# A change to a kernel

A Trainium2 kernel in raw Bass. Each change is traced through the code before it is run; then its result is given, and at the end why.

## The inputs

From the reference program:

~~~python
kernel_name = 'mk_conv_preact_d4_conv_nhwc768_r4_536b5c'
~~~

The reference program's inputs, by name, type and shape:

~~~text
x: float32 [1, 16, 16, 192]
L0_conv_qkv_w: float32 [192, 576]
L0_conv_qkv_b: float32 [576]
L0_conv_proj_w: float32 [192, 192]
L0_conv_proj_b: float32 [192]
L0_conv_rel_pos_h: float32 [31, 16]
L0_conv_rel_pos_w: float32 [31, 16]
L1_conv_wq: float32 [192, 192]
L1_conv_bq: float32 [192]
L1_conv_wk: float32 [192, 192]
L1_conv_bk: float32 [192]
L1_conv_wv: float32 [192, 192]
L1_conv_bv: float32 [192]
L1_conv_wo: float32 [192, 192]
L1_conv_bo: float32 [192]
L1_conv_attn_biases: float32 [12, 2]
L1_conv_ln1_g: float32 [192]
L1_conv_ln1_b: float32 [192]
L1_conv_ln3_g: float32 [192]
L1_conv_ln3_b: float32 [192]
L1_conv_w1: float32 [192, 768]
L1_conv_b1: float32 [768]
L1_conv_w2: float32 [768, 192]
L1_conv_b2: float32 [192]
L2_conv_registers: float32 [16, 192]
L2_conv_qkv_w: float32 [576, 192]
L2_conv_qkv_b: float32 [576]
L2_conv_out_w: float32 [192, 192]
L2_conv_out_b: float32 [192]
L3_conv_qkv_w: float32 [576, 192]
L3_conv_qkv_b: float32 [576]
L3_conv_proj_w: float32 [192, 192]
L3_conv_proj_b: float32 [192]
L3_conv_rel_pos_h: float32 [63, 16]
L3_conv_rel_pos_w: float32 [63, 16]
~~~

## The kernel

This version passes the check below. Parts that the changes do not touch are left out, as marked.

~~~python
from contextlib import ExitStack
import numpy as np
import concourse.bass as bass
from concourse import mybir
from concourse.alu_op_type import AluOpType as ALU
ACT = mybir.ActivationFunctionType
AX = mybir.AxisListType
F32 = mybir.dt.float32
F32R = mybir.dt.float32r
BF16 = mybir.dt.bfloat16
SIDE = 16
T = SIDE * SIDE
C = 192
CC = 96
NC = C // CC
HD = 16
NH = C // HD
HPC = CC // HD
P = 128
NG = 3
GH = 4
NPR = 6
DMA_WARM = (2, 3, 0, 2)
TURNS = ((0,), (1,), (2, 3), (4, 5), (6, 7), (8, 9, 10, 11))
COPIES = ((0,), (1,), (2, 3), (4, 5), (6, 7), (8, 9), (10, 11))
TURN_OF = {h: t for t, heads in enumerate(TURNS) for h in heads}
COPY_OF = {h: c for c, heads in enumerate(COPIES) for h in heads}
REG_SLOTS = (2, 6, 10)
AFTER_MAXIMA = (8, 9)
COPIED_AFTER = {1: 2, 2: 3, 4: 4, 6: 5, 7: 6}
NREG = 16
FF = 768
FM = FF // P
KEY0 = NREG
REG1 = KEY0 + T
KW = REG1 + 32
REACH = (SIDE // 2 + 3) * SIDE
WINDOW = NREG + REACH
GN_GROUP = C // 32
GN_EPS = 1e-5
LN_EPS = 1e-5
NREL = 2 * SIDE - 1
QK_SCALE = HD ** -0.5
MASKED = -2.0 ** 100
LAYERS = 4
REL_LAYERS = (0, 3)
TURNED = HD // 2 * HPC
KEYS_AT = 64
PACKED = KEYS_AT + TURNED
Q2 = NG * P
BLOCKS = 7
FREE = P - BLOCKS * HD
Q_HIGH, Q_LOW, Q_AGAIN, ROW_HIGH, COL_HIGH, ROW_LOW, COL_LOW = range(BLOCKS)
VEC = {name: 2 * n for n, name in enumerate(
    [f"bk{l}" for l in range(LAYERS)] + ["bkp"]
    + [f"{v}{l}" for l in range(LAYERS) for v in ("bq", "bo")] + ["bqp", "ln1g", "ln1b", "ln3g", "ln3b", "b2"])}
HOT_HALF = NH // 2
SCALED = ("w0", "w2", "w1", "wp", "w3")
def build(nc, a, out):
    with ExitStack() as ctx:
        def sb(name, shape, dt=F32):
            return ctx.enter_context(nc.sbuf_tensor(name, shape, dt))
        def key_column(l):
            return Q2 if l in REL_LAYERS else C
        def rows_of(stack, block, first=0, last=T):
            return stack[FREE + block:P:BLOCKS, :, first:last]
        def ps(name, shape):
            return ctx.enter_context(nc.psum_tensor(name, shape, F32))
        X = sb("X", [CC, NC, T])
        XN = sb("XN", [CC, NC, T])
        FL = sb("FL", [CC, NC, T])
        DV = sb("DV", [CC, NC, T])
        SQ = sb("SQ", [CC, NC, T])
        EPS = sb("EPS", [P, 1])
        ONES = sb("ONES", [1, P])
        VE = sb("VE", [P, 2])
        Y0 = sb("Y0", [P, 2])
        YN = sb("YN", [P, 2])
        QF = sb("QF", [CC, NC, T])
        KF = sb("KF", [CC, NC, T])
        QH = sb("QH", [CC, NC, T], F32R)
        QL = sb("QL", [CC, NC, T], F32R)
        KH = sb("KH", [CC, NC, T], F32R)
        KL = sb("KL", [CC, NC, T], F32R)
        QHL = sb("QHL", [P, NG, T], F32R)
        RF = {part: sb(f"RF{part}", [TURNED, NC, T]) for part in "qk"}
        RH = sb("RH", [P, NG, T], F32R)
        RL = sb("RL", [P, NG, T], F32R)
        QS = [sb(f"QS{i}", [P, NH, T], F32R) for i in range(2)]
        KS = sb("KS", [P, NH, KW], F32R)
        VX = sb("VX", [P, 2, NH, 32])
        VR = sb("VR", [P, NH, 32])
        PR = sb("PR", [P, NPR, 2 * T])
        PG = [sb(f"PG{i}", [P, T]) for i in range(2)]
        NM = sb("NM", [P, len(TURNS), 2, P], F32R)
        TURNED_U = sb("TURNED_U", [P, T // 32, 32])
        TURNED_O = sb("TURNED_O", [P, T // 32, 32])
        RD = sb("RD", [P, T // 32, 1])
        O = [sb(f"O{i}", [P, T]) for i in range(NG)]
        SUMS = sb("SUMS", [CC, NC, 2])
        SQUARED = sb("SQUARED", [CC, NC, T])
        GM = sb("GM", [CC, NC, 2])
        GT = sb("GT", [CC, 6, NC])
        WQKV = [sb(f"WQKV{l}", [CC, NC, key_column(l) + 2 * C]) for l in range(LAYERS)]
        WP = sb("WP", [CC, NC, NC * PACKED])
        WO = [sb(f"WO{l}", [P, NG, C]) for l in range(LAYERS)]
        VB = sb("VB", [1, LAYERS, C])
# ... lines 108 to 110 left out
        VECS = sb("VECS", [PACKED, 2 * len(VEC)])
        QBIAS = sb("QBIAS", [P, len(REL_LAYERS), NG])
        RELT = sb("RELT", [P, 4, GH * 32])
        RELH = sb("RELH", [P, 4, GH * 32], F32R)
        RELL = sb("RELL", [P, 4, GH * 32], F32R)
        ROPE = sb("ROPE", [PACKED, 2, T])
        GAVG = sb("GAVG", [CC, CC])
        ONESC = sb("ONESC", [CC, CC])
        HOT = sb("HOT", [P, T])
        PCOL = sb("PCOL", [P, 3])
        ABT = sb("ABT", [P, 2, NH])
        ABH = sb("ABH", [P, 2, NH], F32R)
        ABL = sb("ABL", [P, 2, NH])
        ABS = sb("ABS", [P, 3, NH])
        REGT = sb("REGT", [CC, NC, P])
        KRF = sb("KRF", [CC, NC, NREG])
        KRH = sb("KRH", [CC, NC, NREG], F32R)
        KRL = sb("KRL", [CC, NC, NREG], F32R)
        VRB = sb("VRB", [P, C])
        WARM = sb("WARM", [P, 512], BF16)
        IDF = sb("IDF", [P, P])
        IDR = sb("IDR", [P, P], F32R)
        RINGS = [[ps(f"RING{r}{i}", [P, 512]) for i in range(2)] for r in range(2)]
        PA = ps("PA", [P, 512])
        PB = ps("PB", [P, 512])
        PC = [ps(f"PC{i}", [P, 512]) for i in range(2)]
        def hidden(m):
            return PR[:, m // 2, m % 2 * T:(m % 2 + 1) * T]
        RING_OF = {"q": 1, "w": 1, "vr": 1, "r": 1, "e": 1, "f": 1}
        MAXIMA = [PB, RINGS[0][1], RINGS[0][0]]
        def ring_order(l):
            found = [("q", l, 0), ("w", l, 0)] if l in REL_LAYERS else []
            found += [("vr", 1, 0)] if l == 1 else []
            for h in range(NH):
                if l == 2 and h in REG_SLOTS:
                    found.append(("r", l, h // GH))
                if h not in AFTER_MAXIMA:
                    found.append(("e", l, h))
            if l == 1:
                found += [("f", l, m) for m in range(FM // 2)]
            return found
        def readers(kind, l, i):
            return {"e": [("probs", i + 1)], "r": [("reg probs", i + 1)],
                    "f": [("hid", 2 * i + 2)], "q": [("ql", NG)], "w": [("rel l", 4)], "vr": [("vr", 1)]}[kind]
        uses = [[], []]
        for l in range(LAYERS):
            for use in ring_order(l):
                uses[RING_OF[use[0]]].append(use)
        number = {use: n for ring in uses for n, use in enumerate(ring)}
        def rel_bank(l, w, b):
            if w == 0:
                return PC[b]
            return slot("w", l, 0) if b else PA
        def rel_psum(l, w, b):
            terms = rel_bank(l, w, b)[0:64, 0:NG * P]
            if w == 0:
                return terms.rearrange("p (r g c) -> p g r c", r=SIDE // 2, g=NG)
            return terms.rearrange("p (c g r) -> p g r c", c=SIDE // 2, g=NG)
        def q_psum(l, g):
            return PA[:, g * T:(g + 1) * T] if g < 2 else slot("q", l, 0)[:, 0:T]
        def chunk_psum(part, l, i):
            bank = PA if part == "q" else PB
            if l not in REL_LAYERS:
                return (PC[part == "k"] if i else bank)[0:CC, 0:T]
            return bank[0:CC, i * T:(i + 1) * T]
        def swapped_rows(part):
            return slice(KEYS_AT, PACKED) if part == "k" else slice(0, TURNED)
        def swapped_psum(i):
            return (PC[0] if i else PA)[0:PACKED, T:2 * T]
        def rel_part(tile, w, b):
            if w == 0:
                return tile[0:64, :, :].rearrange("p g (b r c) -> p b g r c", b=2, r=SIDE // 2)[:, b]
            return tile[64:128, :, :].rearrange("p g (r b c) -> p b g r c", r=SIDE, b=2)[:, b]
        def reach(l, k):
            if l != 2:
                return slice(0, T)
            return slice(T - REACH, T) if k else slice(0, REACH)
        def half(tile, l, k):
            n = REACH if l == 2 else T
            return tile[:, k * n:(k + 1) * n]
        def turn_bank(t):
            return PC[1] if t in (1, 3) else PA
        def exponents(l, h):
            return RINGS[0][h % 2] if h in AFTER_MAXIMA else slot("e", l, h)
        def slot(*use):
            return RINGS[RING_OF[use[0]]][number[use] % 2]
# ... lines 197 to 211 left out
        signals |= {"q psum": {0: NG, 1: NC, 2: NC, 3: NG}, "k psum": {0: 1, 1: NC, 2: NC, 3: 1},
                    "turned": {1: 4 * NC}, "qf": {1: NC}, "kf": {1: NC},
                    "qh": {0: NG, 1: NC, 2: NC, 3: NG}, "ql": {0: NG, 1: NC, 2: NC, 3: NG},
                    "q stack": {l: (7 if l in REL_LAYERS else 3) * 16 for l in range(LAYERS)}, "later heads": {l: 4 * 16 for l in (1, 2)}, "later keys": {l: 2 * 16 for l in (1, 2)}}
        signals |= {"x": {l: 3 * NC if l == 1 else NC for l in range(LAYERS)}, "sums": {0: 1}}
        signals |= {name: {l: count for l in REL_LAYERS} for name, count in {
            "rel psum": 4, "rel h": 4, "rel l": 4, "second heads": 4 * 16, "third heads": 4 * 16,
            "second queries": 3 * 16, "third queries": 3 * 16}.items()}
        signals |= {name: {t: count for t in (1, 3)} for name, count in {
            "ln mean": 1, "dev": 2, "sq": 2, "ln var psum": 1, "ln ve": 1, "ln ln": 1, "ln y0": 1, "ln yn": 1, "ln spread": 1, "ln t": 2, "ni": 2}.items()}
        signals |= {name: {2: NG} for name in ("reg psum", "reg probs")}
        signals |= {name: {1: 0} for name in ("kr f", "vr", "hid")}
        names += [name for name in signals if name not in names]
        sems = {name: ctx.enter_context(nc.semaphore(name.replace(" ", "_"))) for name in names}
        def sem(name):
            return sems[name]
        def upto(name, l, count):
            return sems[name], sum(c for k, c in signals[name].items() if k < l) + count
        def loaded(eng, *what):
            for name in what:
                eng.wait_ge(sem(f"{name} loaded"), 16)
        def vec(name, i, rows=slice(0, CC)):
            return VECS[rows, VEC[name] + i:VEC[name] + i + 1]
        block = ctx.enter_context(nc.Block())
        @block.sync
        def _(sync):
            def load(wanted):
                for name, tile, src in wanted:
                    dst = tile[:, :, :] if len(tile.shape) == 3 else tile[:, :]
                    sync.dma_start(dst, a[src]).then_inc(sem(f"{name} loaded"), 16)
            load(loads)
            for l in range(LAYERS):
                def move(signal, stack, src, done, count=None):
                    sync.wait_ge(*upto(signal, l, count or signals[signal][l]))
                    sync.dma_start(stack.bitcast(F32), src.bitcast(F32)).then_inc(sem(done), 16)
                queries = QS[l % 2]
                if l == 1:
                    sync.wait_ge(sem("ab rows"), NH)
                if l not in REL_LAYERS:
# ... lines 251 to 256 left out
                    continue
                def move_group(signal, block, src, g, count):
                    move(signal, rows_of(queries, block)[:, g * GH:(g + 1) * GH], src[:, g, :],
                         ("q stack", "second heads", "third heads")[g], count)
                def high_queries(g):
                    for block in (Q_AGAIN, Q_HIGH):
                        move_group("qh", block, QHL[0:64], g, g + 1)
                def low_queries(g):
                    move_group("ql", Q_LOW, QHL[64:128], g, g + 1)
# ... lines 266 to 269 left out
                for block in (Q_HIGH, Q_LOW):
                    move("kh", rows_of(KS, block, KEY0, REG1), KH[:, :, :], "k stack")
                move("kl", rows_of(KS, Q_AGAIN, KEY0, REG1), KL[:, :, :], "k stack")
                for g in range(NG):
                    for w in range(2):
                        for name, block, src in (("rel h", ROW_HIGH, RH), ("rel l", ROW_LOW, RL)):
                            move_group(name, block + w, src[64 * w:64 * w + 64], g, 2 * w + 2)
                if l == 0:
                    sync.wait_ge(*upto("third heads", 0, 4 * 16))
                    load(later_loads)
            sync.wait_ge(*upto("x", 3, 1))
            sync.dma_start(out[:, 0, :], X[:, 0, :]).then_inc(sem("stored"), 16)
            sync.wait_ge(sem("stored"), 32)
# ... lines 283 to 302 left out
            def scale_keys(name, w, first=C):
                loaded(pool, name)
                g.tensor_scalar(w[:, :, first:first + C], w[:, :, first:first + C], QK_SCALE, None, ALU.mult)\
                    .then_inc(sem("k scaled"), 1)
                pool.wait_ge(sem("k scaled"), 2 + SCALED.index(name))
# ... lines 308 to 315 left out
            def move_later_keys(l):
                pool.wait_ge(*upto("kh", l, NC))
                for block in (Q_HIGH, Q_LOW):
                    pool.dma_start(rows_of(KS, block, KEY0, REG1)[:, HPC:NH].bitcast(F32), KH[:, 1, :].bitcast(F32))\
                        .then_inc(sem("later keys"), 16)
# ... lines 321 to 368 left out
                    g.tensor_tensor(QL[:, 1, :], QF[:, 1, :], QH[:, 1, :].bitcast(F32), ALU.subtract).then_inc(sem("ql"), 1)
                    move_later_keys(1)
        @block.scalar
        def _(act):
            n = [0]
            def link(ins):
                n[0] += 1
                ins.then_inc(sem("act chain"), 1)
                act.wait_ge(sem("act chain"), n[0])
            A = nc.scalar.activation
            def rel_parts():
                loaded(act, "relt")
                A(RELH[:, :, :], RELT[:, :, :], ACT.Copy).then_inc(sem("rel hi"), 1)
            def hot_rows():
                loaded(act, "hot")
                A(KS[:, 0:HOT_HALF, KEY0:REG1], HOT[:, None, :].to_broadcast([P, HOT_HALF, T]), ACT.Copy)\
                    .then_inc(sem("hot rows"), 1)
            def register_keys():
                act.wait_ge(sem("kr psum"), 1)
                for i in range(NC):
                    A(KRF[:, i, :], RINGS[0][1][0:CC, i * NREG:(i + 1) * NREG], ACT.Identity,
                      bias=vec("bk2", i)).then_inc(sem("kr f"), 1)
            def squares(l):
                if l == 0:
                    loaded(act, "x")
                for i in range(NC):
                    if l:
                        act.wait_ge(*upto("x", l - 1, signals["x"][l - 1] - NC + i + 1))
                    A(SQUARED[:, i, :], X[:, i, :], ACT.Square, accum_out=SUMS[:, i, 1:2]).then_inc(sem("squares"), 1)
            def rsqrt_gn(l):
                act.wait_ge(*upto("ve", l, NC))
                if l == 0:
                    act.wait_ge(sem("eps"), 1)
                link(A(GT[:, 1, :], GT[:, 0, :], ACT.Ln, scale=-1.0, bias=EPS[0:CC, :]))
                A(GT[:, 2, :], GT[:, 1, :], ACT.Exp, scale=-0.5).then_inc(sem("y0"), 1)
            def layer_norm(t):
                for i in range(NC):
                    act.wait_ge(*upto("dev", t, i + 1))
                    A(SQ[:, i, :], DV[:, i, :], ACT.Square).then_inc(sem("sq"), 1)
                act.wait_ge(*upto("ln var psum", t, 1))
                A(Y0[:, :], PB[:, 0:2], ACT.Ln, bias=EPS[:, :]).then_inc(sem("ln ln"), 1)
                act.wait_ge(*upto("ln ln", t, 1))
                A(Y0[:, :], Y0[:, :], ACT.Exp, scale=-0.5).then_inc(sem("ln y0"), 1)
                g, b = ("ln1g", "ln1b") if t == 1 else ("ln3g", "ln3b")
                for i in range(NC):
                    act.wait_ge(*upto("ln t", t, i + 1))
                    A(XN[:, i, :], SQ[:, i, :], ACT.Identity, bias=vec(b, i), scale=vec(g, i))\
                        .then_inc(sem("ni"), 1)
            def k_high(l, i):
                act.wait_ge(*upto("k psum", l, i + 1 if l == 2 else 1))
                A(KH[:, i, :], chunk_psum("k", l, i), ACT.Identity, bias=vec(f"bk{l}", i)).then_inc(sem("kh"), 1)
            def move_keys(l):
                act.wait_ge(*upto("kh", l, 1))
                for block in (Q_HIGH, Q_LOW):
                    act.dma_start(rows_of(KS, block, KEY0, REG1)[:, 0:HPC].bitcast(F32), KH[:, 0, :].bitcast(F32))\
                        .then_inc(sem("k stack"), 16)
            def queries_keys(l):
                if l == 1:
                    for i in range(NC):
                        act.wait_ge(*upto("qf", 1, i + 1))
                        A(QH[:, i, :], QF[:, i, :], ACT.Copy).then_inc(sem("qh"), 1)
                        act.wait_ge(*upto("kf", 1, i + 1))
                        A(KH[:, i, :], KF[:, i, :], ACT.Copy).then_inc(sem("kh"), 1)
                        if i == 0:
                            move_keys(l)
                if l == 2:
                    for i in range(NC):
                        act.wait_ge(*upto("q psum", l, i + 1))
                        A(QH[:, i, :], chunk_psum("q", l, i), ACT.Identity, bias=vec("bq2", i))\
                            .then_inc(sem("qh"), 1)
                        k_high(l, i)
                        if i == 0:
                            move_keys(l)
                if l in REL_LAYERS:
                    if l == 0:
                        loaded(act, "qbias")
                    for g in range(NG):
                        act.wait_ge(*upto("q psum", l, max(g + 1, 2)))
                        A(QHL[:, g, :], q_psum(l, g), ACT.Identity, bias=QBIAS[:, REL_LAYERS.index(l), g:g + 1])\
                            .then_inc(sem("qh"), 1)
                if l in REL_LAYERS:
                    for i in range(NC):
                        k_high(l, i)
                    for w in range(2):
                        for b in range(2):
                            act.wait_ge(*upto("rel psum", l, 2 * w + b + 1))
                            A(rel_part(RH, w, b), rel_psum(l, w, b), ACT.Copy).then_inc(sem("rel h"), 1)
            def value_columns(l):
                act.wait_ge(*upto("v psum", l, 1))
                if l == 0:
                    act.wait_ge(sem("backgrounds"), 2)
                for c in range(2):
                    A(VX[:, c, :, 0:HD], RINGS[0][0][:, c * C:(c + 1) * C].rearrange("p (h d) -> p h d", h=NH),
                      ACT.Copy).then_inc(sem("v"), 1)
            def maxima(l, c):
                heads = COPIES[c]
                t = TURN_OF[heads[0]]
                act.wait_ge(*upto("mt psum", l, t + 1))
                A(QS[l % 2][0:GH, heads[0]:heads[-1] + 1, :], turn_bank(t)[0:GH, None, 0:T].to_broadcast([GH, len(heads), T]),
                  ACT.Copy).then_inc(sem("mt"), 1)
            def probs(l, h):
                act.wait_ge(*upto("scores", l, h + 1))
                if h >= NPR:
                    act.wait_ge(*upto("pv", l, h - NPR + 1))
                n = 2 * (REACH if l == 2 else T)
                A(PR[:, h % NPR, 0:n], exponents(l, h)[:, 0:n], ACT.Exp).then_inc(sem("probs"), 1)
            def reg_probs(l, g):
                act.wait_ge(*upto("reg psum", l, g + 1))
                if g >= 2:
                    act.wait_ge(*upto("pv", l, GH * (g - 1)))
                A(PG[g % 2][:, :], slot("r", l, g)[:, 0:T], ACT.Exp).then_inc(sem("reg probs"), 1)
            act.preload_act_table_set("natural_log_exp_and_others")
            for l in range(LAYERS):
                squares(l)
                rsqrt_gn(l)
                if l == 0:
                    hot_rows()
                    rel_parts()
                if l == 1:
                    register_keys()
                    act.wait_ge(sem("backgrounds"), 6)
                    layer_norm(1)
                queries_keys(l)
                value_columns(l)
                for c in range(2):
                    maxima(l, c)
                for h in range(NH):
                    if l == 2 and h in REG_SLOTS:
                        reg_probs(l, h // GH)
# ... lines 498 to 500 left out
                if l == 1:
# ... lines 502 to 504 left out
                    for m in range(FM):
                        act.wait_ge(sem("hid psum"), m // 2 + 1)
                        A(hidden(m), slot("f", 1, m // 2)[:, m % 2 * T:(m % 2 + 1) * T], ACT.Gelu, bias=B1[:, m:m + 1])\
                            .then_inc(sem("hid"), 1)
                    act.preload_act_table_set("natural_log_exp_and_others")
            act.wait_ge(*upto("x", 3, NC))
            act.dma_start(out[:, 1, :], X[:, 1, :]).then_inc(sem("stored"), 16)
        @block.vector
        def _(dve):
            n = [0]
            def link(ins):
                n[0] += 1
                ins.then_inc(sem("dve chain"), 1)
                dve.wait_ge(sem("dve chain"), n[0])
            V = nc.vector
            def selectors():
                dve.wait_ge(sem("ident"), 1)
                V.tensor_copy(IDR[:, :], IDF[:, :]).then_inc(sem("idr"), 1)
            def rel_parts():
                dve.wait_ge(sem("rel hi"), 1)
                V.tensor_tensor(RELL[:, :, :], RELT[:, :, :], RELH[:, :, :].bitcast(F32), ALU.subtract)\
                    .then_inc(sem("rel lo"), 1)
            def bias_cols():
                loaded(dve, "abt", "pcol")
                r = slice(0, P)
                link(V.tensor_copy(ABH[r], ABT[r]))
                link(V.tensor_tensor(ABL[r], ABT[r], ABH[r].bitcast(F32), ALU.subtract))
                link(V.tensor_scalar(ABS[r, 0:2], ABH[r].bitcast(F32), PCOL[r, 0:1], None, ALU.mult))
                link(V.scalar_tensor_tensor(out=ABS[r, 0:2], in0=ABL[r], scalar=PCOL[r, 1:2], in1=ABS[r, 0:2],
                                            op0=ALU.mult, op1=ALU.add))
                V.tensor_tensor(ABS[r, 2], ABS[r, 0], ABS[r, 1], ALU.subtract).then_inc(sem("ab cols"), 1)
            def group_norm(l, dst):
                if l == 0:
# ... lines 538 to 555 left out
            def layer_norm(t):
                dve.wait_ge(*upto("ln mean", t, 1))
                for i in range(NC):
                    V.tensor_tensor(DV[:, i, :], FL[:, i, :], PA[0:CC, 0:T], ALU.subtract)\
                        .then_inc(sem("dev"), 1)
                dve.wait_ge(*upto("ln ln", t, 1))
                V.tensor_scalar(VE[:, :], PB[:, 0:2], LN_EPS, None, ALU.add).then_inc(sem("ln ve"), 1)
                dve.wait_ge(*upto("ln ve", t, 1))
                dve.wait_ge(*upto("ln y0", t, 1))
                link(V.tensor_tensor(YN[:, :], Y0[:, :], Y0[:, :], ALU.mult))
                link(V.scalar_tensor_tensor(out=YN[:, :], in0=YN[:, :], scalar=-0.5, in1=VE[:, :],
                                            op0=ALU.mult, op1=ALU.mult))
                V.scalar_tensor_tensor(out=YN[:, :], in0=YN[:, :], scalar=1.5, in1=Y0[:, :],
                                       op0=ALU.add, op1=ALU.mult).then_inc(sem("ln yn"), 1)
                dve.wait_ge(*upto("ln spread", t, 1))
                for i in range(NC):
                    V.tensor_tensor(SQ[:, i, :], DV[:, i, :], PC[0][0:CC, 0:T], ALU.mult).then_inc(sem("ln t"), 1)
            def hi_lo(src, hi, lo, src_ready, hi_signal, hi_ready, lo_signal):
                dve.wait_ge(*src_ready)
                V.tensor_copy(hi, src).then_inc(sem(hi_signal), 1)
                dve.wait_ge(*hi_ready)
                V.tensor_tensor(lo, src, hi.bitcast(F32), ALU.subtract).then_inc(sem(lo_signal), 1)
            def rotated(part, i, dst, done):
                dve.wait_ge(*upto(f"{part} psum", 1, i + 1))
                V.scalar_tensor_tensor(out=dst[:, i, :], in0=chunk_psum(part, 1, i), scalar=vec(f"b{part}1", i),
                                       in1=ROPE[0:CC, 0, :], op0=ALU.add, op1=ALU.mult).then_inc(sem("turned"), 1)
                rows = swapped_rows(part)
                V.scalar_tensor_tensor(out=RF[part][:, i, :], in0=swapped_psum(i)[rows], scalar=vec(f"b{part}p", i, rows),
                                       in1=ROPE[rows, 1, :], op0=ALU.add, op1=ALU.mult).then_inc(sem("turned"), 1)
                if part == "k" or i == 0:
                    dve.wait_ge(sem("turned"), 4 * i + (4 if part == "k" else 2))
                    V.tensor_tensor(dst[0:TURNED, i, :], dst[0:TURNED, i, :], RF[part][:, i, :], ALU.add).then_inc(sem(done), 1)
            def rotated_low(part, i, src, hi, lo):
                dve.wait_ge(*upto(f"{part}h", 1, i + 1))
                V.tensor_tensor(lo[:, i, :], src[:, i, :], hi[:, i, :].bitcast(F32), ALU.subtract)\
                    .then_inc(sem(f"{part}l"), 1)
            def queries_keys(l):
                def low_part(lo, part, hi, bias, ready, done, i):
                    dve.wait_ge(*upto(ready, l, i + 1 if l == 2 else NC))
                    V.scalar_tensor_tensor(out=lo[:, i, :], in0=chunk_psum(part, l, i),
                                           scalar=vec(bias, i), in1=hi[:, i, :].bitcast(F32), op0=ALU.add,
                                           op1=ALU.subtract).then_inc(sem(done), 1)
                if l == 1:
                    loaded(dve, "rope")
                    for i in range(NC):
                        rotated("q", i, QF, "qf")
                        rotated("k", i, KF, "kf")
                        if i == 0:
                            dve.wait_ge(*upto("qf", 1, 1))
                            rotated_low("q", 0, QF, QH, QL)
                        rotated_low("k", i, KF, KH, KL)
                else:
                    if l == 2:
                        for i in range(NC):
                            low_part(QL, "q", QH, "bq2", "qh", "ql", i)
                            low_part(KL, "k", KH, "bk2", "kh", "kl", i)
                    else:
                        for g in range(NG):
                            dve.wait_ge(*upto("qh", l, max(g + 1, 2)))
                            V.scalar_tensor_tensor(out=QHL[64:128, g, :], in0=q_psum(l, g)[64:128],
                                                   scalar=QBIAS[64:128, REL_LAYERS.index(l), g:g + 1],
                                                   in1=QHL[64:128, g, :].bitcast(F32), op0=ALU.add, op1=ALU.subtract)\
                                .then_inc(sem("ql"), 1)
                        for i in range(NC):
                            low_part(KL, "k", KH, f"bk{l}", "kh", "kl", i)
                if l in REL_LAYERS:
                    for w in range(2):
                        for b in range(2):
                            dve.wait_ge(*upto("rel h", l, 2 * w + b + 1))
                            V.tensor_tensor(rel_part(RL, w, b), rel_psum(l, w, b), rel_part(RH, w, b).bitcast(F32),
                                            ALU.subtract).then_inc(sem("rel l"), 1)
            def maximum(l, h):
                dve.wait_ge(*upto("max psum", l, h + 1))
                n_keys = WINDOW if l == 2 else T
                V.tensor_reduce(NM[:, TURN_OF[h], :, h % GH],
                                MAXIMA[h % 3][:, 0:2 * n_keys].rearrange("p (q k) -> p q k", q=2),
                                AX.X, ALU.max, negate=True).then_inc(sem("max"), 1)
            def normalised(l, g):
                dve.wait_ge(*upto("pv", l, GH * (g + 1)))
                link(V.transpose(TURNED_U[:, :, :].rearrange("p b r -> p (b r)"), PC[g % 2][:, 0:T]))
                link(V.reciprocal(RD[:, :, :], TURNED_U[:, :, HD:HD + 1]))
                link(V.tensor_tensor(TURNED_O[:, :, :], TURNED_U[:, :, :], RD[:, :, :].to_broadcast([P, T // 32, 32]),
                                     ALU.mult))
                V.transpose(O[g][:, :], TURNED_O[:, :, :].rearrange("p b r -> p (b r)")).then_inc(sem("o"), 1)
            def hot_rows():
                loaded(dve, "hot")
                V.tensor_copy(KS[:, HOT_HALF:NH, KEY0:REG1], HOT[:, None, :].to_broadcast([P, NH - HOT_HALF, T]))\
                    .then_inc(sem("hot rows"), 1)
            def registers():
                hi_lo(KRF[:, :, :], KRH[:, :, :], KRL[:, :, :], (sem("kr f"), NC), "kr parts", (sem("kr parts"), 1),
                      "kr parts")
                dve.wait_ge(sem("vr psum"), 1)
                V.tensor_copy(VRB[:, :], slot("vr", 1, 0)[:, 0:C]).then_inc(sem("vr"), 1)
            def register_values():
                dve.wait_ge(sem("vr"), 1)
                dve.wait_ge(sem("backgrounds"), 6)
                loaded(dve, "pcol")
                for j in range(GH):
                    q = slice(32 * j, 32 * j + 32)
                    V.tensor_scalar(VR[q, j:NH:GH, 0:HD],
                                    VRB[q, :].rearrange("p (h d) -> p h d", h=NH)[:, j:NH:GH], PCOL[q, 2:3], None,
                                    ALU.mult).then_inc(sem("vr"), 1)
                    V.tensor_copy(VR[q, j:NH:GH, HD:32], PCOL[q, 2:3, None].to_broadcast([32, NG, HD]))\
                        .then_inc(sem("vr"), 1)
            selectors()
            loaded(dve, "x")
            for l in range(LAYERS):
                group_norm(l, FL if l == 1 else XN)
                if l == 0:
                    loaded(dve, "vecs")
                    hot_rows()
                    rel_parts()
                if l == 1:
                    registers()
                    layer_norm(1)
                queries_keys(l)
                if l == 0:
                    bias_cols()
                for h in range(NH):
                    maximum(l, h)
                for g in range(NG):
# ... lines 677 to 701 left out
        def _(pe):
            M = nc.tensor.matmul
            def keep_warm(bank, n):
                for _ in range(n):
                    M(bank, WARM[:, 0:P], WARM[:, :], start=True, stop=True)
            def take(*use):
                if number[use] >= 2:
                    former = uses[RING_OF[use[0]]][number[use] - 2]
                    for name, count in readers(*former):
                        pe.wait_ge(*upto(name, former[1], count))
                return slot(*use)
            def chunk_ready(ready, n_ready, k):
                pe.wait_ge(ready, n_ready - NC + k + 1)
            def project(dst, w, c0, ready, n_ready):
                for k in range(NC):
                    chunk_ready(ready, n_ready, k)
                    ins = M(dst, w[:, k, c0:c0 + CC], XN[:, k, :], start=(k == 0), stop=(k == NC - 1))
                return ins
            def relative(l, w):
# ... lines 721 to 726 left out
                for i in range(SIDE):
# ... lines 728 to 733 left out
                    if i % 8 == 7:
                        ins.then_inc(sem("rel psum"), 1)
            def value_chunk(l, c):
                s = RINGS[0][0][:, c * C:(c + 1) * C]
                for k in range(NC):
                    M(s, XN[:, k, c * P:(c + 1) * P], WQKV[l][:, k, key_column(l) + C:key_column(l) + 2 * C], start=(k == 0),
                      stop=False)
                ins = M(s, ONES[:, :], VB[0:1, l, :], start=False, stop=True)
                if c:
                    ins.then_inc(sem("v psum"), 1)
            def for_maxima(l, h):
# ... lines 745 to 749 left out
                if h == HPC and l not in REL_LAYERS:
                    pe.wait_ge(*upto("later heads", l, 4 * 16))
                    pe.wait_ge(*upto("later keys", l, 2 * 16))
                if h in (GH, 2 * GH) and l in REL_LAYERS:
                    which = "second" if h == GH else "third"
                    pe.wait_ge(*upto(f"{which} heads", l, 4 * 16))
                    pe.wait_ge(*upto(f"{which} queries", l, 3 * 16))
                for q in range(2):
# ... lines 758 to 765 left out
            def turn_maxima(l, t):
                pe.wait_ge(*upto("max", l, TURNS[t][-1] + 1))
                if t == 0:
                    pe.wait_ge(sem("idr"), 1)
                if t == 1 and l not in REL_LAYERS:
                    pe.wait_ge(*upto("kl", l, NC))
                if t >= 2:
                    former = TURNS[t - 1 if t == len(TURNS) - 1 else t - 2]
                    pe.wait_ge(*upto("mt", l, COPY_OF[former[-1]] + 1))
                for q in range(2):
                    ins = M(turn_bank(t)[:, q * P:(q + 1) * P], NM[:, t, q, :], IDR[:, :], start=True, stop=True)
                ins.then_inc(sem("mt psum"), 1)
            def reg_scores(l, g):
                s = take("r", l, g)
                pe.wait_ge(*upto("mt", l, COPY_OF[GH * g + GH - 1] + 1))
                for j in range(GH):
                    dst = s[32 * j:32 * j + 32, 0:T]
                    ins = M(dst, KS[:, GH * g + j, REG1:KW].bitcast(F32), QS[l % 2][:, GH * g + j, :].bitcast(F32),
                            start=True, stop=True)
                ins.then_inc(sem("reg psum"), 1)
            def scores(l, h):
                if h in AFTER_MAXIMA:
                    pe.wait_ge(*upto("max", l, NH))
                    s = exponents(l, h)
                else:
                    s = take("e", l, h)
                pe.wait_ge(*upto("mt", l, COPY_OF[h] + 1))
                for k in range(2):
                    ins = M(half(s, l, k), KS[:, h, KEY0 + k * P:KEY0 + (k + 1) * P], QS[l % 2][:, h, reach(l, k)],
                            start=True, stop=True)
                ins.then_inc(sem("scores"), 1)
            def values(l, first, k):
# ... lines 798 to 800 left out
                if first == 0:
                    pe.wait_ge(*upto("v", l, 2))
                    if l == 2:
                        pe.wait_ge(sem("vr"), 1 + 2 * GH)
                if first % GH == 0 and g >= 2:
                    pe.wait_ge(*upto("o", l, g - 1))
                if first % GH == 0 and l == 2:
                    pe.wait_ge(*upto("reg probs", l, g + 1))
                def columns(h):
                    return PC[g % 2][32 * (h % GH):32 * (h % GH) + 32, 0:T]
# ... lines 811 to 818 left out
            def out_project(l, g):
                if g == 0:
                    loaded(pe, f"wo{l}")
                pe.wait_ge(*upto("o", l, g + 1))
                for m in range(NC):
                    ins = M(PB[0:CC, m * T:(m + 1) * T], WO[l][:, g, m * CC:(m + 1) * CC], O[g][:, :],
                            start=(g == 0 and m == 0), stop=(g == NG - 1), skip_group_check=True)
                if g == NG - 1:
                    ins.then_inc(sem("y psum"), 1)
            def register_keys():
                s = RINGS[0][1]
                loaded(pe, "w2", "regt")
                pe.wait_ge(sem("k scaled"), 2 + SCALED.index("w2"))
                for m in range(NC):
                    for k in range(NC):
                        ins = M(s[0:CC, m * NREG:(m + 1) * NREG], WQKV[2][:, k, C + m * CC:C + (m + 1) * CC],
                                REGT[:, k, 0:NREG], start=(k == 0), stop=(k == NC - 1))
                ins.then_inc(sem("kr psum"), 1)
            def register_values():
                s = take("vr", 1, 0)
                for k in range(NC):
                    M(s[:, 0:C], REGT[:, k, :], WQKV[2][:, k, 2 * C:3 * C], start=(k == 0), stop=False)
                ins = M(s[:, 0:C], ONES[:, :], VB[0:1, 2, :], start=False, stop=True)
                ins.then_inc(sem("vr psum"), 1)
            def layer_norm(t, free, ready, n_ready):
                for k in range(NC):
                    chunk_ready(ready, n_ready, k)
                    ins = M(PA[0:CC, 0:T], ONESC[:, :], FL[:, k, :], start=(k == 0), stop=(k == NC - 1))
                ins.then_inc(sem("ln mean"), 1)
                keep_warm(free, 4)
                for k in range(NC):
                    pe.wait_ge(*upto("sq", t, k + 1))
                    for q in range(2):
                        ins = M(PB[:, q:q + 1], SQ[:, k, q * P:(q + 1) * P], ONESC[:, 0:1], start=(k == 0 and q == 0),
                                stop=(k == NC - 1), skip_group_check=True)
                ins.then_inc(sem("ln var psum"), 1)
                keep_warm(free, 5)
                pe.wait_ge(*upto("ln yn", t, 1))
                for q in range(2):
                    ins = M(PC[0][0:CC, q * P:(q + 1) * P], YN[:, q:q + 1].to_broadcast([P, CC]), IDF[:, :], start=True, stop=True)
                ins.then_inc(sem("ln spread"), 1)
                keep_warm(free, 4)
            pe.wait_ge(sem("warm"), 1)
            for l in range(LAYERS):
                free = RINGS[0][0][:, :]
                if l:
                    pe.wait_ge(*upto("probs", l - 1, max(AFTER_MAXIMA) + 1))
                keep_warm(free, (7, 3, 8, 8)[l])
                if l == 1:
                    register_keys()
                if l == 0:
                    loaded(pe, "gavg")
                if l == 0:
                    pe.wait_ge(sem("sums"), 1)
                else:
                    pe.wait_ge(*upto("x", l - 1, signals["x"][l - 1]))
                pe.wait_ge(*upto("squares", l, NC))
                M(PA[0:CC, 0:2 * NC], GAVG[:, :], SUMS[:, :, :], start=True, stop=True)\
                    .then_inc(sem("gstats"), 1)
                if l == 1:
                    register_values()
                keep_warm(free, 2 if l == 1 else 7)
                ready = upto("xn", l, NC)
                if l == 1:
                    pe.wait_ge(sem("backgrounds"), 6)
                    pe.wait_ge(sem("kr f"), NC)
                    layer_norm(1, free, *ready)
                    ready = upto("ni", 1, NC)
                loaded(pe, f"w{l}")
                if l in REL_LAYERS:
                    for g in range(NG):
                        dst = q_psum(l, g) if g < 2 else take("q", l, 0)[:, 0:T]
                        for k in range(NC):
                            chunk_ready(*ready, k)
# ... lines 893 to 921 left out
                if l == 0:
                    pe.wait_ge(sem("one rows"), 16)
                    pe.wait_ge(sem("zero rows"), 1)
                    pe.wait_ge(sem("backgrounds"), 4)
                if l == 1:
                    pe.wait_ge(sem("ab rows"), NH)
                if l >= 2:
                    pe.wait_ge(sem("rows clear"), l - 1)
                if l == 2:
                    pe.wait_ge(sem("mask rows"), 4 * 16)
                    pe.wait_ge(sem("kr stack"), 12 * 16)
                pe.wait_ge(*upto("kl", l, NC if l in REL_LAYERS else 1))
                keep_warm(PB[:, :], DMA_WARM[l])
# ... lines 935 to 1005 left out
                        pe.wait_ge(sem("hid"), c + 1)
# ... lines 1007 to 1010 left out
def layouts(inp):
    f32 = np.float32
    heads = np.arange(NH)
# ... lines 1014 to 1018 left out
    def qk_order(l, w):
        by_head = (order_rel, order_turned, order, order_rel)[l]
        q = w[..., np.tile(order2, (1, 2)).reshape(Q2)] if l in REL_LAYERS else w[..., by_head]
        k = w[..., C + by_head]
        return np.concatenate([q, k, w[..., 2 * C:]], -1)
    def chunks(w):
        return np.ascontiguousarray(w.reshape(NC, CC, -1).transpose(1, 0, 2))
    def column(v):
        return v.reshape(NC, CC).T
    def by_quadrant(w):
        padded = np.zeros((NG, GH, 32, C), f32)
        padded[:, :, :HD] = w.reshape(NG, GH, HD, C)
        return np.ascontiguousarray(padded.transpose(1, 2, 0, 3).reshape(P, NG, C))
    def swapped(w):
        return w.reshape(*w.shape[:-1], NH, 2, HD // 2)[..., ::-1, :].reshape(w.shape)
    def toeplitz(rel):
        t = np.zeros((2, HD, GH, 32, GH), f32)
        for j in range(GH):
            t[:, :, j, :NREL, j] = rel[:NREL][::-1].T
        return t.reshape(P, GH * 32)
    L = {k: np.asarray(v) for k, v in inp.items()}
# ... lines 1040 to 1047 left out
    def packed(q, k):
        both = np.zeros((*q.shape[:-1], NC, PACKED), f32)
        for w, first in ((q, 0), (k, KEYS_AT)):
            turned = swapped(w)[..., order_turned].reshape(*w.shape[:-1], NC, CC)[..., :TURNED]
            both[..., first:first + TURNED] = turned
        return both
# ... lines 1054 to 1068 left out
    block = [slice(FREE + b, P, BLOCKS) for b in range(BLOCKS)]
# ... lines 1070 to 1093 left out
    regt = np.zeros((CC, NC, GH, 32), f32)
# ... lines 1095 to 1107 left out
def kernel(**inputs):
    import concourse.bacc as bacc
    from concourse.bass_utils import run_bass_kernel_spmd
    nc = bacc.Bacc("TRN2", target_bir_lowering=False, num_devices=1)
    arrays = layouts(inputs)
    args = {name: nc.dram_tensor(f"in_{name}", v.shape, F32, kind="ExternalInput").ap() for name, v in arrays.items()}
    out = nc.dram_tensor("out_xT", (CC, NC, T), F32, kind="ExternalOutput").ap()
    build(nc, args, out)
    r = run_bass_kernel_spmd(nc, [{f"in_{name}": v for name, v in arrays.items()}], core_ids=[0])
    got = r.results[0]["out_xT"]
    return got.transpose(2, 1, 0).reshape(1, SIDE, SIDE, C)
~~~

## The check

Each version is built for the chip and then run in the instruction-level simulator with its race detector on. The run must end, and the outputs must be finite and agree with the reference within bounds. A version can fail by a data race, a semaphore race, a deadlock, NaN or inf, wrong values, a read of memory that it has not written, or a refusal by the build. The simulator fills memory that was never written with NaN and refuses most reads of bytes that still belong to an earlier tile. The race detector takes semaphore waits and drains, with what follows from them, as order. Queue order serves between TensorE's matmuls and transposes, except in the row-tile case below; on another engine it does not order a compute instruction's write after an earlier compute instruction's read, whatever the distance. It also counts as data races, when nothing orders them, two engines on one PSUM bank and 32-partition quadrant, reads included; two matmuls from different row tiles of one tiling mode into one bank and quadrant; and two Pool instructions in which different Q7 cores both read or both write the same 16 partitions, the cores being counted from each operand's start partition. A wait on an engine's compute instruction covers its earlier compute instructions. Most reads of SBUF or PSUM bytes last written under another tensor's name are refused, padding included.

## Change 1, to the kernel above

~~~diff
--- before.py
+++ after.py
@@ -20,12 +20,13 @@
 NG = 3
 GH = 4
 NPR = 6
-DMA_WARM = (2, 3, 0, 2)
+DMA_WARM = (5, 3, 0, 1)
 TURNS = ((0,), (1,), (2, 3), (4, 5), (6, 7), (8, 9, 10, 11))
 COPIES = ((0,), (1,), (2, 3), (4, 5), (6, 7), (8, 9), (10, 11))
 TURN_OF = {h: t for t, heads in enumerate(TURNS) for h in heads}
 COPY_OF = {h: c for c, heads in enumerate(COPIES) for h in heads}
 REG_SLOTS = (2, 6, 10)
+REL_PARTS = ((0, 0, slice(0, NG)), (0, 1, slice(0, NG)), (1, 0, slice(0, NG)), (1, 1, slice(0, 1)), (1, 1, slice(1, NG)))
 AFTER_MAXIMA = (8, 9)
 COPIED_AFTER = {1: 2, 2: 3, 4: 4, 6: 5, 7: 6}
 NREG = 16
@@ -92,7 +93,7 @@
         VR = sb("VR", [P, NH, 32])
         PR = sb("PR", [P, NPR, 2 * T])
         PG = [sb(f"PG{i}", [P, T]) for i in range(2)]
-        NM = sb("NM", [P, len(TURNS), 2, P], F32R)
+        NM = sb("NM", [P, len(TURNS), 2, 32], F32R)
         TURNED_U = sb("TURNED_U", [P, T // 32, 32])
         TURNED_O = sb("TURNED_O", [P, T // 32, 32])
         RD = sb("RD", [P, T // 32, 1])
@@ -151,7 +152,7 @@
             return found
         def readers(kind, l, i):
             return {"e": [("probs", i + 1)], "r": [("reg probs", i + 1)],
-                    "f": [("hid", 2 * i + 2)], "q": [("ql", NG)], "w": [("rel l", 4)], "vr": [("vr", 1)]}[kind]
+                    "f": [("hid", 2 * i + 2)], "q": [("ql", NG)], "w": [("rel l", len(REL_PARTS))], "vr": [("vr", 1)]}[kind]
         uses = [[], []]
         for l in range(LAYERS):
             for use in ring_order(l):
@@ -215,7 +216,7 @@
                     "q stack": {l: (7 if l in REL_LAYERS else 3) * 16 for l in range(LAYERS)}, "later heads": {l: 4 * 16 for l in (1, 2)}, "later keys": {l: 2 * 16 for l in (1, 2)}}
         signals |= {"x": {l: 3 * NC if l == 1 else NC for l in range(LAYERS)}, "sums": {0: 1}}
         signals |= {name: {l: count for l in REL_LAYERS} for name, count in {
-            "rel psum": 4, "rel h": 4, "rel l": 4, "second heads": 4 * 16, "third heads": 4 * 16,
+            "rel psum": 4, "rel h": len(REL_PARTS), "rel l": len(REL_PARTS), "second heads": 4 * 16, "third heads": 4 * 16,
             "second queries": 3 * 16, "third queries": 3 * 16}.items()}
         signals |= {name: {t: count for t in (1, 3)} for name, count in {
             "ln mean": 1, "dev": 2, "sq": 2, "ln var psum": 1, "ln ve": 1, "ln ln": 1, "ln y0": 1, "ln yn": 1, "ln spread": 1, "ln t": 2, "ni": 2}.items()}
@@ -273,7 +274,7 @@
                 for g in range(NG):
                     for w in range(2):
                         for name, block, src in (("rel h", ROW_HIGH, RH), ("rel l", ROW_LOW, RL)):
-                            move_group(name, block + w, src[64 * w:64 * w + 64], g, 2 * w + 2)
+                            move_group(name, block + w, src[64 * w:64 * w + 64], g, (4 if g == 0 else 5) if w else 2)
                 if l == 0:
                     sync.wait_ge(*upto("third heads", 0, 4 * 16))
                     load(later_loads)
@@ -449,10 +450,11 @@
                 if l in REL_LAYERS:
                     for i in range(NC):
                         k_high(l, i)
-                    for w in range(2):
-                        for b in range(2):
-                            act.wait_ge(*upto("rel psum", l, 2 * w + b + 1))
-                            A(rel_part(RH, w, b), rel_psum(l, w, b), ACT.Copy).then_inc(sem("rel h"), 1)
+                    for w, b, groups in REL_PARTS:
+                        act.wait_ge(*upto("rel psum", l, 2 * w + b + 1))
+                        if groups.start:
+                            act.wait_ge(*upto("rel l", l, len(REL_PARTS) - 1))
+                        A(rel_part(RH, w, b)[:, groups], rel_psum(l, w, b)[:, groups], ACT.Copy).then_inc(sem("rel h"), 1)
             def value_columns(l):
                 act.wait_ge(*upto("v psum", l, 1))
                 if l == 0:
@@ -485,9 +487,9 @@
                     hot_rows()
                     rel_parts()
                 if l == 1:
-                    register_keys()
                     act.wait_ge(sem("backgrounds"), 6)
                     layer_norm(1)
+                    register_keys()
                 queries_keys(l)
                 value_columns(l)
                 for c in range(2):
@@ -619,11 +621,10 @@
                         for i in range(NC):
                             low_part(KL, "k", KH, f"bk{l}", "kh", "kl", i)
                 if l in REL_LAYERS:
-                    for w in range(2):
-                        for b in range(2):
-                            dve.wait_ge(*upto("rel h", l, 2 * w + b + 1))
-                            V.tensor_tensor(rel_part(RL, w, b), rel_psum(l, w, b), rel_part(RH, w, b).bitcast(F32),
-                                            ALU.subtract).then_inc(sem("rel l"), 1)
+                    for n_part, (w, b, groups) in enumerate(REL_PARTS):
+                        dve.wait_ge(*upto("rel h", l, n_part + 1))
+                        V.tensor_tensor(rel_part(RL, w, b)[:, groups], rel_psum(l, w, b)[:, groups],
+                                        rel_part(RH, w, b)[:, groups].bitcast(F32), ALU.subtract).then_inc(sem("rel l"), 1)
             def maximum(l, h):
                 dve.wait_ge(*upto("max psum", l, h + 1))
                 n_keys = WINDOW if l == 2 else T
@@ -666,8 +667,8 @@
                     hot_rows()
                     rel_parts()
                 if l == 1:
+                    layer_norm(1)
                     registers()
-                    layer_norm(1)
                 queries_keys(l)
                 if l == 0:
                     bias_cols()
@@ -773,7 +774,7 @@
                     former = TURNS[t - 1 if t == len(TURNS) - 1 else t - 2]
                     pe.wait_ge(*upto("mt", l, COPY_OF[former[-1]] + 1))
                 for q in range(2):
-                    ins = M(turn_bank(t)[:, q * P:(q + 1) * P], NM[:, t, q, :], IDR[:, :], start=True, stop=True)
+                    ins = M(turn_bank(t)[0:32, q * P:(q + 1) * P], NM[:, t, q, :], IDR[:, :], start=True, stop=True)
                 ins.then_inc(sem("mt psum"), 1)
             def reg_scores(l, g):
                 s = take("r", l, g)
@@ -857,15 +858,13 @@
                 for q in range(2):
                     ins = M(PC[0][0:CC, q * P:(q + 1) * P], YN[:, q:q + 1].to_broadcast([P, CC]), IDF[:, :], start=True, stop=True)
                 ins.then_inc(sem("ln spread"), 1)
-                keep_warm(free, 4)
+                keep_warm(free, 4 if t == 3 else 1)
             pe.wait_ge(sem("warm"), 1)
             for l in range(LAYERS):
                 free = RINGS[0][0][:, :]
                 if l:
                     pe.wait_ge(*upto("probs", l - 1, max(AFTER_MAXIMA) + 1))
-                keep_warm(free, (7, 3, 8, 8)[l])
-                if l == 1:
-                    register_keys()
+                keep_warm(free, (7, 6, 8, 8)[l])
                 if l == 0:
                     loaded(pe, "gavg")
                 if l == 0:
@@ -875,14 +874,15 @@
                 pe.wait_ge(*upto("squares", l, NC))
                 M(PA[0:CC, 0:2 * NC], GAVG[:, :], SUMS[:, :, :], start=True, stop=True)\
                     .then_inc(sem("gstats"), 1)
+                keep_warm(free, 2 if l == 1 else 7)
                 if l == 1:
                     register_values()
-                keep_warm(free, 2 if l == 1 else 7)
+                    keep_warm(free, 2)
                 ready = upto("xn", l, NC)
                 if l == 1:
                     pe.wait_ge(sem("backgrounds"), 6)
-                    pe.wait_ge(sem("kr f"), NC)
                     layer_norm(1, free, *ready)
+                    register_keys()
                     ready = upto("ni", 1, NC)
                 loaded(pe, f"w{l}")
                 if l in REL_LAYERS:
@@ -925,6 +925,7 @@
                     pe.wait_ge(sem("backgrounds"), 4)
                 if l == 1:
                     pe.wait_ge(sem("ab rows"), NH)
+                    pe.wait_ge(sem("kr f"), NC)
                 if l >= 2:
                     pe.wait_ge(sem("rows clear"), l - 1)
                 if l == 2:
~~~

### Trace

**Step 1. The hunks in order.**
- `DMA_WARM` changes how many dummy matmuls go into PB in layers 0 and 3. `REL_PARTS` lists five (w, b, groups) parts.
- `NM` shrinks from 128 to 32 in its last dimension (F32R, SBUF).
- The `"w"` reader count and the `rel h`/`rel l` totals go from 4 to 5.
- `move_group` counts for the relative terms become 2, 4 or 5.
- The ACT and DVE relative loops run over `REL_PARTS`, and ACT gains a wait on `rel l`.
- ACT `register_keys` and DVE `registers` move after `layer_norm(1)`.
- `turn_maxima` writes partitions 0:32 of PA or PC[1].
- Three `keep_warm` counts change, and one call is added.
- PE `register_keys` (RINGS[0][1], semaphore `kr psum`) moves from the start of layer 1 to after `layer_norm`. `register_values` now precedes it.
- The `kr f` wait on PE moves to just before the maxima.

**Step 2. Warm-up counts.** `keep_warm(PB[:, :], DMA_WARM[l])` runs 5 times in layer 0 and once in layer 3. These are further matmuls of the same form on one queue into the same bank. `free` is RINGS[0][0] as before, after the `probs` wait of the preceding layer. No new operand appears.

**Step 3. Can the five relative parts deadlock or collide in PSUM?** Parts 0 to 3 wait for `rel psum` 1, 2, 3, 4 and part 4 waits for 4 again.
- Banks in order are PC[0], PC[1], PA, slot w, slot w.
- ACT part 3 reads slot w group 0, and DVE part 3 waits for `rel h` 4, so it follows.
- ACT part 4 has `groups.start` = 1 and waits for `rel l` 4, which DVE posts after its part 3. DVE part 4 then waits for `rel h` 5.
- Slices with start 0 skip the extra wait, and there the banks differ: ACT reads PC[1] while DVE reads PC[0].

ACT and DVE therefore alternate on slot w without a cycle. In layer 3 `upto` starts from 5, since the `signals` totals were changed too.

**Step 4. Do the DMA counts cover the groups moved?** For w = 0, count 2 covers both column halves of all groups. For w = 1 and g = 0, count 4 covers (1,0) and (1,1) group 0. For g = 1 and g = 2, count 5 includes `slice(1, NG)`. ACT's late write goes to other group bytes than the g = 0 DMA reads. The `"w"` reader now asks for 5. Covered.

**Step 5. Smaller NM.** `maximum` writes `NM[:, TURN_OF[h], :, h % GH]`, columns 0 to 3. Head 0 uses turn 0 column 0, head 5 uses turn 3 column 1, and head 11 uses turn 5 column 3. All are below 32. The matmul has K = 128, 32 stationary columns and 128 moving columns, so `[0:32, q*P:(q+1)*P]` matches. `maxima` reads `[0:GH]`, inside what was written. The initial fill of the other NM columns is in lines left out. The narrower matmul still has K = 128 from partition 0 and so spans all rows, so it brings in no second row tile.

**Step 6. Does the new order of register work on ACT, DVE and PE close a cycle?**
- PE runs gstats, `register_values`, `layer_norm`, `register_keys`, then projections.
- ACT runs `layer_norm`, then waits for `kr psum`.
- DVE runs `layer_norm`, then waits for `kr f`, then `vr psum`.

PE's `layer_norm` needs `sq` and `ln yn`, which come from ACT and DVE before either reaches the register work. PE's later `kr f` wait follows `kr psum` in its queue. No cycle.

**Step 7. Is RINGS[0][1] safe?** `MAXIMA[1]` is this bank. `pe.wait_ge(sem("kr f"), NC)` stands in the layer 1 waits ahead of the maxima, so ACT's two bias reads are finished before head 1 writes there. The earlier user, exponents of head 9 in layer 0, was read under `probs`, and PE waits for `max(AFTER_MAXIMA) + 1` = 10. Closed.

**Step 8. Which waits travelled with PE `register_keys`?** Its lines are `loaded(pe, "w2", "regt")` and `pe.wait_ge(sem("k scaled"), 2 + SCALED.index("w2"))`, that is 3. Formerly it ran before gstats, so both loads had been awaited when `register_values` ran.

Now `register_values` comes first. Its body is `take("vr", 1, 0)`, then `M(s[:, 0:C], REGT[:, k, :], WQKV[2][:, k, 2 * C:3 * C], ...)`, then the VB matmul. It has no `loaded` call. `take` waits only on readers of the ring slot.

**Step 9. Does another wait order those loads before the matmul?** Printed PE waits in layer 1 ahead of `register_values` are `probs` of layer 0, `x` of layer 0 and `squares` of layer 1.
- `x` and `squares` concern X and SUMS. Nothing printed in their ACT chain waits for `w2 loaded` or `regt loaded`; DVE's part in group_norm is left out.
- Pool's `scale_keys` waits for w2, but its result reaches PE through `k scaled` 3, which is now waited for later. `backgrounds` 6 is also later.
- `regt loaded` is awaited nowhere else in the printed code.
- `loaded(pe, "wo0")` is another DMA's semaphore. The Trainium skill's DMA page states that completion is not FIFO per issuing engine and that only the full semaphore count shows a DMA's data landed. The arrival of `wo0` orders neither the `w2` load nor the `regt` load before the matmul.

Pool, group_norm and some PE lines are left out, so an unseen wait cannot be excluded. In the printed lines, though, the REGT write by DMA and the PE read have no order, and neither does the WQKV[2] value-column write.

**Step 10. How would it show?** If the loads are late, the matmul reads never-written SBUF or NaN. If they land early, as the long layer 0 makes likely, the values are right, yet the race detector still sees a DMA write and a PE read with no semaphore between them. Later waits in `register_keys` come after the read and cannot repair it.

**Step 11. Weighing.** The relative split, the NM shrink and the `kr f` move close on printed waits. The fault is the unawaited REGT and WQKV[2] reads in `register_values`. It holds for every schedule, because it is a missing order. The likely report is a data race; an uninitialised read is the lesser possibility, and so is a hidden wait that saves the version.

Verdict before the run: it fails with a data race (chance of passing: 12 in 100).

### Result

The version failed with a data race.

~~~text
RaceCondition: Single-core race (core 0)
READ(WQKV2) without proper synchronization with prior op WRITE(WQKV2) that updates w2_loaded to 16, but this READ only waited on w2_loaded >= 0. The prior op is SDMA packets on HWDGE queue of SP (qSPDynamicHW) engines 0,1,2,3,4,5,6,7,8,9,10,11,12,13,14,15 (#29 on engine 0).
Prior Instruction I-101 :  SP DMACopy out=[dt.float32@WQKV2_set:[[1152, 96], [1, 1152]]] in=[dt.float32@in_w2_set:[[1152, 96], [1, 1152]]] queue=qSPDynamicHW mode=Copy oob_is_err=True cce_op=AluOpType.bypass single_packet=False ant_dge_precooked=True  update:S[w2_loaded]+=16
Current Instruction I-1378 :  PE Matmult wait:S[probs]>=11 out=[dt.float32@RING10_set:[[512, 128], [1, 192]]] in=[dt.float32@WQKV2_set+384:[[1152, 96], [1, 192]], dt.float32@REGT_set:[[256, 96], [1, 128]]] start_tensor_calc=True stop_tensor_calc=False tile_size=(128, 128) tile_position=(0, 0) 
~~~

## Trying a fix

Steps 8 and 9 found this. PE matmul I-1378 reads WQKV2 from element 384, which is 2 * C, and REGT, with `w2_loaded` waited only to 0 against DMA I-101. Both loads must be awaited inside `register_values`, before its first matmul.

~~~diff
--- before.py
+++ after.py
@@ -838,4 +838,5 @@
             def register_values():
                 s = take("vr", 1, 0)
+                loaded(pe, "w2", "regt")
                 for k in range(NC):
                     M(s[:, 0:C], REGT[:, k, :], WQKV[2][:, k, 2 * C:3 * C], start=(k == 0), stop=False)
~~~

The two waits for 16 put both DMA writes before the reads of WQKV[2] and REGT. PE waited for the same loads even earlier before the change, so no deadlock should come of them. The key scaling touches columns C to 2 * C only, so its wait may stay in `register_keys`. The risk left is a second fault behind this one, in the moved register work, the narrower NM or the split relative parts, where some lines are left out. Chance of passing: 86 in 100.

The patched version passed the check.

The run confirms that the two waits close the race; the patched version was not run on a chip. This cures the fault and keeps change 1 whole. The `loaded(pe, "w2", "regt")` left in `register_keys` is now redundant; the `k scaled` wait there is not. "Both loads must be awaited inside `register_values`" is too strong: waits just before its call would serve too. The forecast's "columns C to 2 * C only" guesses at a left-out call of `scale_keys`.

## Why change 1 failed

The deciding rule is stated by the Trainium skill's DMA page: only the full semaphore count shows that a load's data has landed.

Before change 1, PE ran `register_keys` ahead of `register_values` in layer 1, so its `loaded(pe, "w2", "regt")` also covered the later function on the same queue. Change 1 moved `register_keys` behind `register_values`, which had no load wait of its own, so PE read `WQKV[2]` without waiting for `w2 loaded`.

A chip has the same missing order and could read stale weights; how often it would is not run.

The trace in hindsight. The forecast before the change was run was right. Steps 8 and 9 decided it, by listing the waits that left with `register_keys` and finding none printed ahead of `register_values`. Step 9 left open a wait hidden in `group_norm`, Pool or the omitted PE lines; the message closes that for the `WQKV[2]` read. It does not name REGT as racing, though the patched version waits for both loads in the earlier function. Step 11's choice of a race over an uninitialised read is settled too. Step 5 left the initial fill of the other NM columns to omitted lines; the patched version passed with the smaller NM in place.

To carry over. When a function that holds a load wait is moved later on a queue, check each function it used to precede for reads of the same loaded tensors, and give the wait to whichever now reads first.
